# A change to a kernel

A Trainium2 kernel in raw Bass. Each change is traced through the code before it is run; then its result is given, and at the end why.

## The inputs

From the reference program:

~~~python
kernel_name = 'mk_flamingo_gated_d4_seqx_r4_9e7516'
~~~

The reference program's inputs, by name, type and shape:

~~~text
x: float32 [8, 112, 1024]
ctx_4096: float32 [8, 375, 1024]
g_xattn: float32 [4]
g_ffn: float32 [4]
L0_xattn_Wq: float32 [1536, 1024]
L0_xattn_Wk: float32 [384, 1024]
L0_xattn_Wv: float32 [384, 1024]
L0_xattn_Wo: float32 [1024, 1536]
L0_ffn_qweight: int8 [1024, 1024]
L0_ffn_wparams: float32 [1024]
L0_ffn_bias: float32 [1024]
L1_xattn_Wq: float32 [1024, 1024]
L1_xattn_bq: float32 [1024]
L1_xattn_Wk: float32 [1024, 1024]
L1_xattn_bk: float32 [1024]
L1_ffn_Wq: float32 [64, 1024]
L1_ffn_Wr: float32 [48, 64]
L1_ffn_aux_keys: float32 [256, 64]
L1_ffn_aux_values: float32 [256, 1024]
L1_ffn_Wvd: float32 [64, 1024]
L1_ffn_Wvu: float32 [1024, 64]
L1_ffn_Wu1: float32 [256, 1024]
L1_ffn_bu1: float32 [256]
L1_ffn_Wu2: float32 [1, 256]
L1_ffn_bu2: float32 [1]
L1_ffn_gate_w1: float32 []
L1_ffn_gate_bias: float32 []
L1_ffn_log_rel: float32 [256]
L2_xattn_Wq: float32 [1024, 1024]
L2_xattn_Wk: float32 [1024, 256]
L2_xattn_Wv: float32 [1024, 256]
L2_xattn_Wo: float32 [1024, 1024]
L2_ffn_w_gate_up: float32 [8192, 1024]
L2_ffn_w_down: float32 [1024, 4096]
L3_xattn_affine_w: float32 [16]
L3_xattn_affine_b: float32 [1]
L3_ffn_gate_w: float32 [8, 1024]
L3_ffn_lora_A: float32 [8, 64, 1024]
L3_ffn_lora_B: float32 [8, 1024, 64]
~~~

## The kernel

This version passes the check below. Parts that the changes do not touch are left out, as marked.

~~~python
from contextlib import ExitStack
import concourse.bass as bass
from concourse import mybir
F32 = mybir.dt.float32
BF16 = mybir.dt.bfloat16
FP8 = mybir.dt.float8e4
I8 = mybir.dt.int8
U32 = mybir.dt.uint32
ALU = mybir.AluOpType
ACT = mybir.ActivationFunctionType
AX = mybir.AxisListType.X
B, Q, D = 8, 112, 1024
CTX = 375
P = 128
KC = D // P
PAIRS = B // 2
# ... lines 17 to 24 left out
        self.full = [ctx.enter_context(nc.semaphore(f"bank_full{k}")) for k in range(8)]
        self.free = [ctx.enter_context(nc.semaphore(f"bank_free{k}")) for k in range(8)]
        self.used = [0] * 8
class Turns:
    def __init__(self, banks, order, rounds):
        self.banks, self.at, self.per = banks, {}, [0] * 8
        for name, k in order:
            self.at[name] = (k, self.per[k])
            self.per[k] += 1
        self.start = list(banks.used)
        for k in range(8):
            banks.used[k] += rounds * self.per[k]
    def tile(self, name):
        return self.banks.tile[self.at[name][0]]
    def full(self, name):
        return self.banks.full[self.at[name][0]]
    def free(self, name):
        return self.banks.free[self.at[name][0]]
    def count(self, name, turn):
        k, n = self.at[name]
        return turn * self.per[k] + (self.start[k] + n + 1)
class Scope:
# ... lines 47 to 50 left out
    def sb(self, name, shape, dt=F32):
        return self.ctx.enter_context(self.nc.sbuf_tensor(f"{self.stage}_{name}", shape, dt))
    def sem(self, name):
        self.sems.append(self.nc.alloc_semaphore(f"{self.stage}_{name}"))
        return self.sems[-1]
# ... lines 56 to 74 left out
class GatherBuffers:
    def __init__(self, nc, ctx, numbers, A):
        self.numbers, self.A = numbers, A
        self.whole = ctx.enter_context(nc.sbuf_tensor("gather_whole", [P, 16, 4096], FP8))
        flat = self.whole[:].rearrange("p u n -> p (u n)")
        self.spread = flat[:, 0:32768].bitcast(BF16).rearrange("p (c n) -> p c n", c=4)
# ... lines 81 to 95 left out
        self.identb = s.sb("identb", [P, P], BF16)
# ... lines 97 to 101 left out
def setup(nc, C, banks, g_xattn, g_ffn, masks):
    with ExitStack() as ctx:
# ... lines 104 to 120 left out
        def _(pe):
            for k in range(8):
                pe.sem_inc(banks.free[k], 1)
def stream_x(sp, x, x_in, x_out, x_loaded, x_done, x_stored):
    for s in range(2):
        sp.dma_start(x[:, s, :], x_in[s]).then_inc(x_loaded[s], 16)
    def store(b, p, s):
        sp.wait_ge(x_done, b + 1)
        sp.dma_start(x_out[b], x[:, s, :]).then_inc(x_stored[s], 16)
        sp.wait_ge(x_stored[s], p * 16 + 16)
# ... lines 131 to 140 left out
def stream_ahead(sp, x, z, x_in, x_out, x_loaded, z_loaded, x_done, x_stored, z_used, at_last):
    for s in range(2):
        sp.dma_start(x[:, s, :], x_in[s]).then_inc(x_loaded[s], 16)
    def pair(p, last):
# ... lines 145 to 150 left out
        for s in range(2):
            sp.wait_ge(x_done, p * 2 + (s + 1))
            sp.dma_start(x_out[p * 2 + s], x[:, s, :]).then_inc(x_stored[s], 16)
            sp.wait_ge(x_stored[s], p * 16 + 16)
# ... lines 155 to 186 left out
class Nearest:
# ... lines 188 to 197 left out
    def credits(self, dve):
        dve.sem_inc(self.xy_free, self.slots)
        dve.sem_inc(self.sq_free, len(self.work))
        dve.sem_inc(self.rank_stored, 16)
# ... lines 202 to 206 left out
    def begin(self, dve, b, slot, turn):
        dve.wait_ge(self.xy_loaded[slot], turn * 32 + 32)
# ... lines 209 to 217 left out
    def sort(self, dve, b, slot, i, k):
# ... lines 219 to 234 left out
        if i == n - 1:
            dve.sem_inc(self.xy_free, 1)
            dve.sem_inc(self.rank_ready, 1)
    def store(self, eng, b):
        t0, n = self.tiles[0], len(self.tiles)
        eng.wait_ge(self.rank_ready, b + 1)
        eng.dma_start(self.ranks[b][:, t0:t0 + n, :].rearrange("p t k -> p (t k)"), self.rank[:].rearrange("p t a k -> p (t a k)"))\
           .then_inc(self.rank_stored, 16)
# ... lines 243 to 253 left out
def quantised_ffn(nc, C, banks, gate, x_in, x_out, qweightT, wparams, bias, ahead):
# ... lines 255 to 257 left out
    with ExitStack() as ctx:
        s_ = Scope(nc, ctx, "qffn")
# ... lines 260 to 272 left out
        q_ready, qT_ready, bias_added, x_done, x_stored = (
            s_.sem(n) for n in ("q_ready", "qT_ready", "bias_added", "x_done", "x_stored"))
# ... lines 275 to 278 left out
        def _(sp):
# ... lines 280 to 289 left out
            for b in range(B):
                sp.wait_ge(x_done, b + 1)
                sp.dma_start(x_out[b], x[:, b, :]).then_inc(x_stored, 16)
                if b == 1:
                    sp.wait_ge(x_stored, 32)
                    ahead.load(sp, "z")
            sp.wait_ge(x_stored, 16 * B)
        @block.vector
        def _(dve):
# ... lines 299 to 326 left out
            def finished(b):
                dve.wait_ge(bias_added, b + 1)
                for n in range(2):
                    t = ("y", b, n)
                    dve.wait_ge(turns.full(t), turns.count(t, 0))
                    dve.scalar_tensor_tensor(out=turns.tile(t)[0:Q, :], in0=turns.tile(t)[0:Q, :], scalar=ascale[:, b, :],
                                             in1=wp[:, n * 512:(n + 1) * 512], op0=ALU.mult, op1=ALU.mult)
                dve.drain()
                for n in range(2):
                    t = ("y", b, n)
                    c = slice(n * 512, (n + 1) * 512)
                    op = dve.tensor_tensor(x[:, b, c], turns.tile(t)[0:Q, :], x[:, b, c], ALU.add)
                    op.then_inc(turns.free(t), 1)
                dve.drain().then_inc(x_done, 1)
# ... lines 341 to 376 left out
        def _(act):
# ... lines 378 to 383 left out
            def cast(i):
                act.copy(w[:, i * KP:(i + 1) * KP, :], w8[:, i * KP:(i + 1) * KP, :]).then_inc(w_cast, 1)
# ... lines 386 to 393 left out
            for b in range(B):
# ... lines 395 to 403 left out
                act.copy(qT[:, b % 2, :, :], o[:, 0:KC * Q].rearrange("p (k q) -> p k q", k=KC)).then_inc(turns.free(t), 1)
# ... lines 405 to 415 left out
def turn_rows(pe, C, turns, src, name, s, p, n=2):
# ... lines 417 to 423 left out
def copy_turned(act, turns, dst, name, s, p, ready, n=2):
# ... lines 425 to 438 left out
def plain_attention(nc, C, banks, gate, x_in, x_out, A, nearest, early, ahead):
    SCALE = float(D) ** -0.5
    with ExitStack() as ctx:
        s_ = Scope(nc, ctx, "plain")
# ... lines 443 to 455 left out
        x_stored = [s_.sem(f"x_stored{i}") for i in range(2)]
# ... lines 457 to 534 left out
        def _(act):
# ... lines 536 to 538 left out
            def pair(p, last):
# ... lines 540 to 570 left out
                points.store(act, p * 2 + 1)
                if not last:
# ... lines 573 to 577 left out
        def _(dve):
            for s in range(2):
                dve.sem_inc(ctx_free[s], 1)
            points.credits(dve)
            norm.in_place(dve, z, z_loaded, 0, z_ready)
            def pair(p, last):
# ... lines 584 to 607 left out
                if not last:
                    norm.in_place(dve, z, z_loaded, p + 1, z_ready)
                for s in range(2):
                    dve.wait_ge(x_loaded[s], p * 16 + 16)
                    for h in range(2):
                        t = ("o", s, h)
                        c = slice(h * 512, (h + 1) * 512)
# ... lines 615 to 620 left out
def memory_ffn(nc, C, banks, gate, x_in, x_out, A, early, ahead):
    BOT, RDIM, NSLOT, HU = 64, 48, 256, 256
    TAU_LOW, TAU_HIGH, EARLY_EXIT = 0.5, 2.0, 0.05
    with ExitStack() as ctx:
        s_ = Scope(nc, ctx, "mem")
# ... lines 626 to 653 left out
        max_ready, w_ready, wT_ready, v_ready, x_done, x_stored = (
            s_.sem(n) for n in ("max_ready", "w_ready", "wT_ready", "v_ready", "x_done", "x_stored"))
        order = [(("zT", 0, s, h), h) for s in range(2) for h in range(2)] + [(("query", 0), 2), (("hid", 0), 3), ("rk", 4), ("av", 5)]
        order += [("lsum", 6), (("rq", 0), 2)]
        for p in range(PAIRS):
            order += [(("scores", p, 0), 6), (("scores", p, 1), 7), (("learned", p), 3)]
            if p + 1 < PAIRS:
                order += [(("zT", p + 1, s, h), h) for s in range(2) for h in range(2)] + [(("query", p + 1), 2), (("hid", p + 1), 3)]
            order += [(("wT", p, 0), 4), (("wT", p, 1), 5), (("v", p), 7)]
            if p + 1 < PAIRS:
                order.append((("rq", p + 1), 2))
            order += [(("o", p, s, h), (4, 5, 0, 1)[2 * s + h]) for s in range(2) for h in range(2)]
        turns = Turns(banks, order, 1)
# ... lines 667 to 673 left out
        def _(sp):
# ... lines 675 to 678 left out
            for dst, src in tables:
                sp.dma_start(dst[:], src).then_inc(table_loaded, 16)
# ... lines 681 to 684 left out
            for b in range(B):
                sp.wait_ge(x_done, b + 1)
                sp.dma_start(x_out[b], x[b]).then_inc(x_stored, 16)
            sp.wait_ge(x_stored, 16 * B)
        @block.gpsimd
        def _(pool):
            for dst, src in small:
                pool.dma_start(dst[:], src).then_inc(small_loaded, 16)
        @block.tensor
        def _(pe):
            def turned(p):
                for s in range(2):
                    pe.wait_ge(z_ready, p * 2 + (s + 1))
                    zs = z[:, 2 * (p % 2) + s]
                    for h in range(2):
                        t = ("zT", p, s, h)
                        pe.wait_ge(turns.free(t), turns.count(t, 0))
                        for k in range(4):
                            c = (4 * h + k) * P
                            mm = pe.transpose(turns.tile(t)[:, k * Q:(k + 1) * Q], zs[:, c:c + P], C.ident[0:Q, 0:Q])
                        mm.then_inc(turns.full(t), 1)
# ... lines 706 to 784 left out
            turned(0)
# ... lines 786 to 790 left out
            for p in range(PAIRS):
                more = p + 1 < PAIRS
                scores(p)
                if more:
                    turned(p + 1)
# ... lines 796 to 805 left out
        def _(act):
            def turned(p):
                if p > 0:
                    act.wait_ge(turns.full(("hid", p - 1)), turns.count(("hid", p - 1), 0))
                for s in range(2):
                    for h in range(2):
                        t = ("zT", p, s, h)
                        act.wait_ge(turns.full(t), turns.count(t, 0))
                        act.activation(zT[:, 4 * h:4 * h + 4, s * Q:(s + 1) * Q], turns.tile(t)[:, 0:4 * Q].rearrange("p (k q) -> p k q", k=4),
                                       ACT.Copy).then_inc(turns.free(t), 1)
                    act.drain().then_inc(zT_ready, 1)
# ... lines 817 to 834 left out
            for dst, src in projections:
                act.dma_start(dst[:], src).then_inc(proj_loaded, 16)
            act.wait_ge(var_ready, 1)
            act.activation(std[:, 0:2], std[:, 0:2], ACT.Sqrt).then_inc(std_ready, 1)
            turned(0)
# ... lines 840 to 855 left out
            for p in range(PAIRS):
                more = p + 1 < PAIRS
                if more:
                    turned(p + 1)
# ... lines 860 to 878 left out
        def _(dve):
# ... lines 880 to 886 left out
            def variances(first, last):
                dve.drain()
                dve.tensor_scalar(std[:, first:last], mv[:, first:last, 1], EPS, None, ALU.add).then_inc(var_ready, 1)
            def coefficients(first, last, n):
                r = slice(first, last)
# ... lines 892 to 961 left out
            for p in range(PAIRS):
# ... lines 963 to 981 left out
                if p + 2 < PAIRS:
# ... lines 983 to 993 left out
                for s in range(2):
                    b = 2 * p + s
                    for h in range(2):
                        t = ("o", p, s, h)
                        c = slice(h * 512, (h + 1) * 512)
# ... lines 999 to 1003 left out
def latent_attention(nc, C, banks, gate, x_in, x_out, A, nearest):
    H, KV, HD = 16, 4, 96
    G = H // KV
    S = CTX + Q
# ... lines 1008 to 1011 left out
    with ExitStack() as ctx:
        s_ = Scope(nc, ctx, "latent")
# ... lines 1014 to 1016 left out
        hT = s_.sb("hT", [P, KC, S])
# ... lines 1018 to 1028 left out
        x_stored = [s_.sem(f"x_stored{i}") for i in range(2)]
# ... lines 1030 to 1032 left out
        max_ready, exp_ready, sum_ready, probs_ready, pT_ready, half_done, oT_ready, y_ready, x_done = (
            s_.sem(n) for n in ("max_ready", "exp_ready", "sum_ready", "probs_ready", "pT_ready", "half_done", "oT_ready",
# ... lines 1035 to 1039 left out
        turns = Turns(banks, order, B)
        block = ctx.enter_context(nc.Block())
        def every(eng, sequence):
            with eng.Fori(0, PAIRS - 1) as p:
                for s in range(2):
                    sequence(p, s, False)
            for s in range(2):
                sequence(PAIRS - 1, s, s == 1)
        @block.sync
        def _(sp):
            def load_x(b, s):
                sp.dma_start(x[:, s, :], x_in[b]).then_inc(x_loaded[s], 16)
            def load_rest(b):
                sp.wait_ge(hT_free, b + 1)
                sp.dma_start(hT[:, :, 0:CTX], A["ctxT"][b].rearrange("(k p) n -> p k n", p=P)).then_inc(ctx_loaded, 16)
# ... lines 1055 to 1059 left out
            def sequence(p, s, last):
                b = p * 2 + s
                if not last:
                    load_rest(b + 1)
                sp.wait_ge(x_done, b + 1)
                sp.dma_start(x_out[b], x[:, s, :]).then_inc(x_stored[s], 16)
                sp.wait_ge(x_stored[s], p * 16 + 16)
                if not isinstance(p, int):
                    load_x(b + 2, s)
            every(sp, sequence)
            points.stored(sp)
        @block.gpsimd
        def _(pool):
            pool.sem_inc(y_free, 1)
# ... lines 1074 to 1077 left out
            with pool.Fori(0, PAIRS) as p:
                for s in range(2):
                    for h in range(H):
                        pool.wait_ge(sum_ready, (p * 2 + s) * H + (h + 1))
                        pool.sem_inc(passed, 1)
# ... lines 1083 to 1087 left out
                    pool.sem_inc(y_free, 1)
        @block.tensor
        def _(pe):
# ... lines 1091 to 1096 left out
            def sequence(b):
# ... lines 1098 to 1100 left out
                for i in range(CTILES):
                    fill(("v", i), b, lambda k: hT[:, k, i * CT:(i + 1) * CT], lambda k: wv[:, k, :], CT, DK, KC)
                pe.wait_ge(zT_ready, b + 1)
                fill(("v", 3), b, lambda k: hT[:, k, CTX:S], lambda k: wv[:, k, :], Q, DK, KC)
                pe.wait_ge(wk_loaded, 16)
                for i in range(3):
                    fill(("k", i), b, lambda k: wk[:, k, i * P:(i + 1) * P], lambda k: hT[:, k, :], P, S, KC)
                pe.wait_ge(wq_loaded, 16)
                def queries(i):
                    t = ("qT", i)
                    pe.wait_ge(turns.free(t), turns.count(t, b))
                    for c in range(3):
                        for k in range(KC):
                            mm = pe.matmul(turns.tile(t)[:, c * Q:(c + 1) * Q], wq[:, k, (3 * i + c) * P:(3 * i + c + 1) * P],
                                           hT[:, k, CTX:S], start=(k == 0), stop=(k == KC - 1))
# ... lines 1116 to 1119 left out
                def outputs(i):
# ... lines 1121 to 1128 left out
                    mm.then_inc(turns.full(t) if half else half_done, 1)
# ... lines 1130 to 1166 left out
            with pe.Fori(0, B) as b:
                sequence(b)
        @block.scalar
        def _(act):
# ... lines 1171 to 1173 left out
            def sequence(p, s, last):
                b = p * 2 + s
                def empty(t, dst, src, scale=1.0):
                    act.wait_ge(turns.full(t), turns.count(t, b))
                    act.activation(dst, src, ACT.Copy, scale=scale).then_inc(turns.free(t), 1)
                copy_turned(act, turns, hT[:, :, CTX:S], "zT", 0, b, zT_ready)
# ... lines 1180 to 1194 left out
                def queries(i):
# ... lines 1196 to 1204 left out
                    if i == 3:
                        act.sem_inc(hT_free, 1)
# ... lines 1207 to 1229 left out
                points.store(act, b)
                outputs(KV - 2)
                if not last:
# ... lines 1233 to 1235 left out
                if not last:
# ... lines 1237 to 1241 left out
            every(act, sequence)
        @block.vector
        def _(dve):
            dve.sem_inc(hT_free, 1)
            points.credits(dve)
            def begun(b, slot, turn):
                dve.wait_ge(x_loaded[slot], turn * 16 + 16)
# ... lines 1249 to 1254 left out
            def sequence(p, s, last):
                b = p * 2 + s
                for i in range(2, 5):
                    points.sort(dve, b, 0, i, (5 * s + i) % 2)
                for step in range(H + 3):
                    h = step
                    if h < H:
                        t = ("S", h)
                        dve.wait_ge(turns.full(t), turns.count(t, b))
                        dve.tensor_reduce(nmax[:, h:h + 1], turns.tile(t)[0:Q, 0:S], AX, ALU.max, negate=True)\
                           .then_inc(max_ready, 1)
                    h = step - 1
                    if 0 <= h < H:
                        dve.wait_ge(exp_ready, b * H + (h + 1))
                        dve.reciprocal(rsum[:, h:h + 1], rsum[:, h:h + 1]).then_inc(sum_ready, 1)
                    h = step - 3
                    if h >= 0:
                        i = h // 2
                        t = ("pT", h)
                        dve.wait_ge(turns.full(t), turns.count(t, b))
                        if h % 2 == 0 and i >= 2:
                            if i % 2 == 0:
                                dve.wait_ge(half_done, b * KV + (i // 2))
                            else:
                                dve.wait_ge(turns.full(("o", i // 2 - 1)), turns.count(("o", i // 2 - 1), b))
                        dve.tensor_copy(pT[0:CT, i % 2, 0:3, h % 2, :], turns.tile(t)[0:CT, 0:3 * Q].rearrange("p (k q) -> p k q", k=3))
                        dve.tensor_copy(pT[0:Q, i % 2, 3, h % 2, :], turns.tile(t)[0:Q, 3 * Q:4 * Q]).then_inc(turns.free(t), 1)
                        dve.drain().then_inc(pT_ready, 1)
                if not last:
                    begun(b + 1, 1 - s, p + s)
            every(dve, sequence)
def grouped_attention(nc, C, banks, gate, x_in, x_out, A, wall, scales, codes, early, nearest, numbers, spare):
    HD, QUADS = 32, 8
# ... lines 1288 to 1292 left out
    PLAN = [([("k0", 0, 4)], ["w0"], [("k0", 4, 6)], [("k0", 6, 8), "w1", "o"]),
# ... lines 1294 to 1300 left out
    with ExitStack() as ctx:
        s_ = Scope(nc, ctx, "grouped")
# ... lines 1303 to 1324 left out
        x_stored = [s_.sem(f"x_stored{i}") for i in range(2)]
# ... lines 1326 to 1354 left out
        for g in range(BEGIN, END):
            first, middle, ahead, last = PLAN[g % QUADS]
            def uses(items):
                for item in items:
# ... lines 1359 to 1363 left out
                    elif t[0] == "qT":
                        order.extend([(("qT", t[1], i), 6 + i) for i in range(2)])
                    elif t[0] == "o":
# ... lines 1367 to 1373 left out
            uses(first)
# ... lines 1375 to 1380 left out
            uses(last)
        turns = Turns(banks, order, 1)
# ... lines 1383 to 1386 left out
        def _(sp):
# ... lines 1388 to 1405 left out
            for b in range(-1, B + 1):
# ... lines 1407 to 1419 left out
                if b >= 1:
                    sp.wait_ge(x_done, b)
                    sp.dma_start(x_out[b - 1], x[:, (b - 1) % 2, :]).then_inc(x_stored[(b - 1) % 2], 16)
                    if b + 1 < B:
                        sp.wait_ge(x_stored[(b - 1) % 2], (b - 1) // 2 * 16 + 16)
# ... lines 1425 to 1440 left out
            for i in range(2):
                sp.wait_ge(x_stored[i], 16 * PAIRS)
                sp.wait_ge(code_stored[i], 32 * 3 * PAIRS)
        @block.tensor
        def _(pe):
# ... lines 1446 to 1454 left out
            def do(items, g):
                for item in items:
# ... lines 1457 to 1462 left out
                    elif kind == "w":
# ... lines 1464 to 1466 left out
                        for k in range(KC):
                            mm = pe.transpose(o[:, k * P:(k + 1) * P], rounded[:, i % 2, k * P:(k + 1) * P], C.identb[:])
                        mm.then_inc(turns.full(t), 1)
                    elif kind == "k":
# ... lines 1471 to 1475 left out
                    elif kind == "v":
                        chunks(t, item, lambda k: cT[n % 2][:, k, i * CT:(i + 1) * CT], lambda k: wv[:, k, :], CT, DKV)
                    elif kind == "zT":
                        pe.wait_ge(z_ready, n + 1)
                        turn_rows(pe, C, turns, z, "zT", n, 0)
                    elif kind == "q":
                        pe.wait_ge(zT_ready, n + 1)
                        chunks(t, item, lambda k: zT[:, k, :], lambda k: wq[:, k, i * 512:(i + 1) * 512], Q, 512)
                    elif kind == "qT":
# ... lines 1485 to 1489 left out
            def scored(g):
# ... lines 1491 to 1494 left out
                for j in range(4):
                    t = ("S", g, j)
                    r = slice(j * HD, (j + 1) * HD)
# ... lines 1498 to 1500 left out
            def turned(g, k):
                t = ("pT", g, k)
                if k == 0:
                    pe.wait_ge(probs_ready, 4 * g + 4)
                pe.wait_ge(turns.free(t), turns.count(t, 0))
                for j in range(4):
                    mm = pe.transpose(turns.tile(t)[0:CT, j * Q:(j + 1) * Q], pr[:, g % 2, j, k * CT:(k + 1) * CT], C.ident[0:Q, 0:Q])
                mm.then_inc(turns.full(t), 1)
# ... lines 1509 to 1522 left out
            for g in range(BEGIN, END):
                first, middle, ahead, last = PLAN[g % QUADS]
# ... lines 1525 to 1528 left out
                do(first, g)
                if 0 <= g - 1 < N:
                    turned(g - 1, 0)
                    turned(g - 1, 1)
                do(middle, g)
                do(ahead, g)
                if 0 <= g - 1 < N:
                    turned(g - 1, 2)
                do(last, g)
        @block.scalar
        def _(act):
            def empty(t, dst, src, scale=1.0):
                act.wait_ge(turns.full(t), turns.count(t, 0))
                act.activation(dst, src, ACT.Copy, scale=scale).then_inc(turns.free(t), 1)
            def do(items, g):
                for item in items:
# ... lines 1545 to 1550 left out
                    elif kind == "w":
# ... lines 1552 to 1557 left out
                        act.copy(o, turns.tile(t)[:].bitcast(BF16).rearrange("p (k c) -> p k c", c=P), saturate=False)\
# ... lines 1559 to 1561 left out
                    elif kind == "k":
                        empty(t, kT[:, n % 2, i, :], turns.tile(t)[:, 0:CTX])
                        act.drain().then_inc(k_ready, 1)
                    elif kind == "v":
# ... lines 1566 to 1568 left out
                    elif kind == "zT":
                        copy_turned(act, turns, zT, "zT", n, 0, zT_ready)
                    elif kind == "q":
# ... lines 1572 to 1574 left out
                    elif kind == "qT":
# ... lines 1576 to 1595 left out
            for g in range(BEGIN, END):
                first, middle, ahead, last = PLAN[g % QUADS]
# ... lines 1598 to 1604 left out
                do(first, g)
# ... lines 1606 to 1609 left out
                do(last, g)
# ... lines 1611 to 1618 left out
        def _(dve):
# ... lines 1620 to 1628 left out
            def scaled(u):
                slot, m = u % 2, 4 if u % 3 < 2 else 1
                sc, rs = scale[:, slot, 0:m], rscale[:, slot, 0:m]
                if m == 1:
                    dve.tensor_reduce(sc, part[:], AX, ALU.max)
                    dve.drain()
                divide(dve, sc, rs, 7.0)
                dve.tensor_scalar(sc, sc, 1e-8, None, ALU.max)
                dve.drain()
                dve.reciprocal(rs, sc)
# ... lines 1639 to 1672 left out
            def result(n, i):
                t = ("y", n, i)
                c = slice(i * 512, (i + 1) * 512)
# ... lines 1676 to 1682 left out
            def numbered():
# ... lines 1684 to 1690 left out
                for b in range(B):
                    one = slice(b * P, (b + 1) * P)
# ... lines 1693 to 1700 left out
            for g in range(BEGIN, END):
                first, middle, ahead, last = PLAN[g % QUADS]
# ... lines 1703 to 1720 left out
                rounded_for(last, g)
# ... lines 1722 to 1728 left out
def hadamard_ffn(nc, C, banks, gate, x_in, x_out, A, scales, codes, gather, early):
    F, NF, STEPS = 4096, 32, 8
    G = NF // STEPS
    with ExitStack() as ctx:
        s_ = Scope(nc, ctx, "ffn")
        wgu, wd = gather.whole, s_.sb("wd", [P, 8, F], FP8)
        sgu, sd = s_.sb("sgu", [P, 16, 4]), s_.sb("sd", [P, 8, 4])
        had = s_.sb("had", [P, P])
        sdb = s_.sb("sdb", [Q, D])
        x, z = s_.sb("x", [Q, 2, D]), s_.sb("z", [Q, D])
        ha, hb = s_.sb("ha", [Q, F]), s_.sb("hb", [Q, F])
        y = s_.sb("y", [Q, 512])
        q, hq = s_.sb("q", [Q, D], BF16), s_.sb("hq", [Q, F], BF16)
        qT, hqT = s_.sb("qT", [P, KC, Q], BF16), s_.sb("hqT", [P, NF, Q], BF16)
        h = s_.sb("h", [P, NF, Q])
        gs, sl, us = (s_.sb(n, [P, 2, G, Q]) for n in ("gs", "sl", "us"))
        sxb = s_.sb("sxb", [P, Q])
        rsx, rsh, sx, sh = (*(s_.sb(n, [Q, 1]) for n in ("rsx", "rsh")), *(s_.sb(n, [Q, 2]) for n in ("sx", "sh")))
# ... lines 1747 to 1751 left out
        x_stored = [s_.sem(f"x_stored{i}") for i in range(2)]
        q_ready, qT_ready, gs_ready, sl_ready, us_ready, h_ready = (
            s_.sem(n) for n in ("q_ready", "qT_ready", "gs_ready", "sl_ready", "us_ready", "h_ready"))
        ha_ready, ha_free, hq_ready, hqT_ready, x_done = (
            s_.sem(n) for n in ("ha_ready", "ha_free", "hq_ready", "hqT_ready", "x_done"))
        prep = Turns(banks, [(("sd", i), 6 + i) for i in range(2)], 1)
        order = [("xT", 0), ("sx", 1)]
        for j in range(STEPS):
# ... lines 1760 to 1766 stand in the diff
            with eng.Fori(0, PAIRS - 2) as p:
                for s in range(2):
                    sequence(p * 2 + (1 + s), 1 - s, p + s, False, True, True)
            for b in range(B - 3, B):
                sequence(b, b % 2, b // 2, False, b + 1 < B, b + 2 < B)
        @block.sync
        def _(sp):
            sp.dma_start(z[:], x_in[0]).then_inc(z_loaded, 16)
# ... lines 1775 to 1781 left out
            sp.dma_start(wd[:].bitcast(U32), codes[16:24].rearrange("u p w -> p u w")).then_inc(wd_loaded, 16)
# ... lines 1783 to 1786 left out
            def store(b, slot, turn):
                sp.wait_ge(x_done, b + 1)
                sp.dma_start(x_out[b], x[:, slot, :]).then_inc(x_stored[slot], 16)
                sp.wait_ge(x_stored[slot], turn * 16 + 16)
            def sequence(b, slot, turn, first, gate_up, quantise):
                if quantise:
                    sp.wait_ge(q_ready, b + 2)
                    sp.dma_start(z[:], x_in[b + 2]).then_inc(z_loaded, 16)
                if not first:
                    store(b - 1, 1 - slot, turn + (slot - 1))
                    if gate_up:
                        sp.dma_start(x[:, 1 - slot, :], x_in[b + 1]).then_inc(x_loaded[1 - slot], 16)
# ... lines 1799 to 1805 stand in the diff
                t = "xT"
                pe.wait_ge(q_ready, b + 1)
                pe.wait_ge(ahead.free(t), ahead.count(t, b))
                o = ahead.tile(t)[:].bitcast(BF16)
                for k in range(KC):
                    mm = pe.transpose(o[:, k * Q:(k + 1) * Q], q[:, k * P:(k + 1) * P], C.identb[0:Q, 0:Q])
                mm.then_inc(ahead.full(t), 1)
                t = "sx"
                pe.wait_ge(ahead.free(t), ahead.count(t, b))
                pe.matmul(ahead.tile(t)[:, 0:Q], sx[:, slot:slot + 1].broadcast_to([Q, P]), C.ident[0:Q, 0:Q], start=True, stop=True)\
                  .then_inc(ahead.full(t), 1)
            def gate_and_up(b, between=lambda j: None):
                pe.wait_ge(qT_ready, b + 1)
                for j in range(STEPS):
                    between(j)
                    for name, u0 in (("g", 0), ("u", 8)):
                        t = (name, j)
                        pe.wait_ge(ahead.free(t), ahead.count(t, b))
                        pe.sem_inc(passed, 1)
# ... lines 1825 to 1841 left out
            def turned(b, tiles):
                pe.wait_ge(hq_ready, b + 1)
                for i in tiles:
                    t = ("hT", i)
                    pe.wait_ge(behind.free(t), behind.count(t, b))
                    o = behind.tile(t)[:].bitcast(BF16)
                    for c in range(8):
                        mm = pe.transpose(o[:, c * Q:(c + 1) * Q], hq[:, (8 * i + c) * P:(8 * i + c + 1) * P], C.identb[0:Q, 0:Q])
                    mm.then_inc(behind.full(t), 1)
            def down(b, i):
                if i == 0:
                    pe.wait_ge(hqT_ready, b + 1)
                t = ("y", i)
                pe.wait_ge(behind.free(t), behind.count(t, b))
                pe.sem_inc(passed, 1)
                for c in range(NF):
# ... lines 1858 to 1864 stand in the diff
                    pe.wait_ge(turns.free(t), turns.count(t, b))
# ... lines 1866 to 1871 stand in the diff
                    entered(b + 1, 1 - slot)
                if not first:
# ... lines 1874 to 1888 stand in the diff
                act.wait_ge(ahead.full("xT"), ahead.count("xT", b))
                act.copy(qT[:], ahead.tile("xT")[:].bitcast(BF16)[:, 0:KC * Q].rearrange("p (k q) -> p k q", k=KC))\
                   .then_inc(ahead.free("xT"), 1)
                act.wait_ge(ahead.full("sx"), ahead.count("sx", b))
                if not isinstance(b, int) or b > 0:
                    act.wait_ge(gs_ready, b * STEPS)
                act.activation(sxb[:], ahead.tile("sx")[:, 0:Q], ACT.Copy).then_inc(ahead.free("sx"), 1)
                act.drain().then_inc(qT_ready, 1)
            def gate_and_up(b, quantise):
                for j in range(STEPS):
                    if j == STEPS - 1 and quantise:
# ... lines 1900 to 1909 left out
                    act.sem_inc(passed, 1)
# ... lines 1911 to 1919 left out
            for i in range(2):
                t = ("sd", i)
                act.wait_ge(prep.full(t), prep.count(t, 0))
                act.activation(sdb[:, i * 512:(i + 1) * 512], prep.tile(t)[0:Q, :], ACT.Copy,
                               scale=C.gates[0:Q, gate:gate + 1]).then_inc(prep.free(t), 1)
            act.drain().then_inc(sdb_ready, 1)
            def turned(b, tiles):
                for i in tiles:
                    t = ("hT", i)
                    act.wait_ge(behind.full(t), behind.count(t, b))
                    act.copy(hqT[:, 8 * i:8 * i + 8, :], behind.tile(t)[:].bitcast(BF16)[:, 0:8 * Q].rearrange("p (c q) -> p c q", c=8))\
                       .then_inc(behind.free(t), 1)
                if 3 in tiles:
                    act.drain().then_inc(hqT_ready, 1)
            def sequence(b, slot, turn, first, gate_up, quantise):
                act.wait_ge(ha_free, b + 1)
                for i in range(8):
# ... lines 1937 to 1942 stand in the diff
                if gate_up:
                    entered(b + 1)
                if not first:
                    turned(b - 1, (2, 3))
# ... lines 1947 to 1953 stand in the diff
        def _(pool):
            def product(b, j):
                pool.wait_ge(sl_ready, b * STEPS + (j + 1))
                pool.wait_ge(us_ready, b * STEPS + (j + 1))
                pool.tensor_tensor(h[:, G * j:G * j + G, :], sl[:, j % 2], us[:, j % 2], ALU.mult).then_inc(h_ready, 1)
            for j in range(STEPS):
                product(0, j)
            def sequence(b, slot, turn, first, gate_up, quantise):
                if gate_up:
                    for j in range(STEPS):
                        product(b + 1, j)
            rounds(pool, sequence)
# ... lines 1966 to 1971 left out
        def _(dve):
            def reduced(src, scale, rscale, unit=None):
                dve.tensor_reduce(scale, src, AX, ALU.max, apply_absolute_value=True)
                dve.drain()
                divide(dve, scale, rscale, 7.0)
                if unit is not None:
                    dve.tensor_scalar(scale, scale, 2.0 ** -6, unit, ALU.mult, ALU.mult)
                    dve.drain()
                dve.tensor_scalar(scale, scale, 1e-8, None, ALU.max)
                dve.drain()
                dve.reciprocal(rscale, scale)
                dve.drain()
                if unit is not None:
                    dve.tensor_scalar(rscale, rscale, 2.0 ** -6, unit, ALU.mult, ALU.mult)
                    dve.drain()
            def integers(dst, src, rscale):
                dve.tensor_scalar(src, src, rscale, MAGIC, ALU.mult, ALU.add)
                dve.drain()
                return dve.tensor_scalar(dst, src, MAGIC, 7.0, ALU.subtract, ALU.min)
# ... lines 1991 to 1993 left out
            def quantised(b, slot):
                norm.scale(dve, z[:], z[:], 0, b)
                dve.drain()
                if not isinstance(b, int) or b > 0:
                    dve.wait_ge(ahead.full("sx"), ahead.count("sx", b - 1))
                reduced(z[:], sx[:, slot:slot + 1], rsx[:])
                integers(q[:], z[:], rsx[:]).then_inc(q_ready, 1)
            def step(b, j):
                t = ("g", j)
                if j == 0:
                    dve.wait_ge(qT_ready, b + 1)
                dve.wait_ge(ahead.full(t), ahead.count(t, b))
                if j >= 2 or not isinstance(b, int) or b > 0:
                    dve.wait_ge(h_ready, b * STEPS + (j - 1))
# ... lines 2008 to 2016 stand in the diff
            statistics(0)
            quantised(0, 0)
            dve.wait_ge(sgu_loaded, 16)
            for j in range(STEPS):
                if j == STEPS - 1:
                    statistics(1)
# ... lines 2023 to 2045 stand in the diff
                dve.sem_inc(ha_free, 1)
                reduced(hb[:], sh[:, slot:slot + 1], rsh[:], sx[:, slot:slot + 1])
                if gate_up:
                    step(b + 1, 5)
                if not first:
                    finished(b - 1, 1 - slot, turn + (slot - 1), 0)
                if gate_up:
                    step(b + 1, 6)
                if quantise:
                    statistics(b + 2)
                if gate_up:
                    step(b + 1, 7)
                if not first:
                    t = ("hT", 3)
                    dve.wait_ge(behind.full(t), behind.count(t, b - 1))
# ... lines 2061 to 2071 stand in the diff
    RA, ROWS, AR = R * NA, CH + NA, KC * R
    U = B * K
    NE, RANK = 8, 64
    RE = NE * RANK
    ROUNDS = U + 12 + 22
    with ExitStack() as ctx:
        s_ = Scope(nc, ctx, "points")
        s_.sems += early.loaded.values()
        rest_x, z = s_.sb("x", [Q, B - 1, D]), s_.sb("z", [Q, 2, NA * CH])
# ... lines 2081 to 2083 left out
        count, penalty, bias = consts[:, 8:9], consts[:, 9:9 + RA], consts[:, 72:73]
# ... lines 2085 to 2089 left out
        spread, onehot = gather.spread, s_.sb("onehot", [P, 3, D], BF16)
# ... lines 2091 to 2099 left out
        h, hT = s_.sb("h", [Q, RE]), s_.sb("hT", [P, RE // P, Q])
# ... lines 2101 to 2105 left out
        flat_ready, flat_stored, x_stored, zeroed = (s_.sem(n) for n in ("flat_ready", "flat_stored", "x_stored", "zeroed"))
# ... lines 2107 to 2116 left out
        for u in range(ROUNDS):
# ... lines 2118 to 2120 left out
            if k % 4 == 1 and 1 < u <= U + 1:
                order.append((("turn", u // 4 - 1), 3))
# ... lines 2123 to 2128 left out
            for m, t in steps(u):
# ... lines 2130 to 2135 left out
                if t == 13:
                    order.append((("hT", m, 0), 5))
# ... lines 2138 to 2140 left out
        turns = Turns(banks, order, 1)
# ... lines 2142 to 2153 left out
        def _(pe):
# ... lines 2155 to 2173 left out
            def turned(i):
                t = ("turn", i)
                pe.wait_ge(val_ready, 4 * i + 4)
                pe.wait_ge(turns.free(t), turns.count(t, 0))
                for j in range(4):
                    mm = pe.transpose(turns.tile(t)[0:AR, j * P:(j + 1) * P], val[:, (4 * i + j) % K].rearrange("p r t -> p (r t)"),
                                      C.ident[:])
                mm.then_inc(turns.full(t), 1)
# ... lines 2182 to 2196 left out
            def experts(m, t):
# ... lines 2198 to 2208 left out
                if t == 13:
                    pe.wait_ge(h_ready, m + 1)
                    turn_rows(pe, C, turns, h, "hT", m, 0, n=1)
                if t == 15:
                    pe.wait_ge(hT_ready, m + 1)
                if 15 <= t < 19:
                    i = (t - 15) // 2
                    k = (t - 15) % 2 * 2
                    part_of(("o", m, i), hT, lambda k: bT[:, k, i * 512:(i + 1) * 512], [k, k + 1], 512)
            pe.wait_ge(wsel_ready, 1)
            tabled(0)
            for u in range(ROUNDS):
# ... lines 2221 to 2223 left out
                if k % 4 == 1 and 1 < u <= U + 1:
                    turned(u // 4 - 1)
# ... lines 2226 to 2232 left out
        def _(act):
            def turned(i):
                t = ("turn", i)
                act.wait_ge(turns.full(t), turns.count(t, 0))
                op = act.activation(flat[:, i // 4 % 2, :, i % 4 * 4:i % 4 * 4 + 4],
                                    turns.tile(t)[0:AR, :].rearrange("a (j n) -> a n j", j=4), ACT.Copy)
                op.then_inc(turns.free(t), 1)
                if i % 4 == 3:
                    b = i // 4
                    act.drain().then_inc(flat_ready, 1)
                    act.wait_ge(flat_ready, b + 1)
                    act.dma_start(flat_dram[b % 2], flat[:, b % 2].rearrange("a n k -> a (n k)")).then_inc(flat_stored, 16)
# ... lines 2245 to 2248 left out
            def scaled(out, src, i, n, ready):
                act.wait_ge(shift_ready, n + 1)
                act.activation(out, src, ACT.Identity, bias=shift[:, i, :], scale=norm.rstd[:, i, :]).then_inc(ready, 1)
            def experts(m, t):
# ... lines 2253 to 2263 left out
                if t == 14:
                    copy_turned(act, turns, hT, "hT", m, 0, hT_ready, n=1)
                if t == 21:
                    act.wait_ge(x_done, m + 1)
                    act.dma_start(x_out[m], x[m]).then_inc(x_stored, 16)
# ... lines 2269 to 2273 left out
            for u in range(ROUNDS):
# ... lines 2275 to 2277 left out
                if k % 4 == 1 and 1 < u <= U + 1:
                    turned(u // 4 - 1)
# ... lines 2280 to 2287 left out
            act.wait_ge(x_stored, 16 * B)
        @block.vector
        def _(dve):
# ... lines 2291 to 2314 left out
            def marked(u):
# ... lines 2316 to 2319 left out
                dve.tensor_scalar(onehot[0:ROWS, u % 3], spread[0:ROWS, c, k % 4 * D:(k % 4 + 1) * D], count[0:ROWS], None, ALU.is_equal)\
                   .then_inc(onehot_ready, 1)
            def kept(u):
                b, k = u // K, u % K
                t = ("look", u)
                if k % 4 == 0 and b >= 1:
                    v = ("turn", 4 * (b - 1) + k // 4)
# ... lines 2327 to 2363 left out
            def experts(m, t):
# ... lines 2365 to 2381 left out
                if t in (18, 20):
                    g = ("o", m, (t - 18) // 2)
                    c = slice((t - 18) * 256, (t - 18) * 256 + 512)
# ... lines 2385 to 2470 left out
def program(nc, A, x_in, x_out):
    with ExitStack() as ctx:
        banks = Banks(nc, ctx)
        C = Consts(nc, ctx)
        setup(nc, C, banks, A["g_xattn"], A["g_ffn"], A)
# ... lines 2476 to 2483 left out
        latent_attention(nc, C, banks, 0, x[0], x[1], A, idx)
        with ExitStack() as one:
            mem = early(one, "mem", {"x": ([Q, 2, D], [x[3][b] for b in range(2)])}, wu1T="L1_ffn_Wu1T")
            with ExitStack() as two:
                plain = early(two, "plain", {"z": ([Q, 2, D], [x[2][b] for b in range(2)])}, wq="L1_xattn_WqT", wk="L1_xattn_Wk")
                quantised_ffn(nc, C, banks, 4, x[1], x[2], A["L0_ffn_qweightT"], A["L0_ffn_wparams"], A["L0_ffn_bias"], plain)
                plain_attention(nc, C, banks, 1, x[2], x[3], A, idx, plain, mem)
            with ExitStack() as two:
                grouped = early(two, "grouped", {"ctx0": ([P, KC, CTX], A["ctxT"][0].rearrange("(k p) n -> p k n", p=P))},
                                wk="L2_xattn_Wk", wv="L2_xattn_Wv", wq="L2_xattn_Wq", wo="L2_xattn_Wo")
                memory_ffn(nc, C, banks, 5, x[3], x[4], A, mem, grouped)
                grouped_attention(nc, C, banks, 2, x[4], x[5], A, A["L2_weights"], scales, codes, grouped, idx, numbers, mem.sb)
        with ExitStack() as two:
            gather = GatherBuffers(nc, two, numbers, A)
            points = early(two, "points", {"x0": ([Q, D], x[6][0]), "consts": ([P, 73], A["L3_gather_consts"]),
                                           "gT": ([P, KC, 8], fold(A["L3_ffn_gate_wT"]))})
            hadamard_ffn(nc, C, banks, 6, x[5], x[6], A, scales, codes, gather, points)
            gather_experts(nc, C, banks, 3, 7, x[6], x_out, A, gather, points)
# ... lines 2502 to 2511 left out
~~~

## The check

Each version is built for the chip and then run in the instruction-level simulator with its race detector on. The run must end, and the outputs must be finite and agree with the reference within bounds. A version can fail by a data race, a semaphore race, a deadlock, NaN or inf, wrong values, a read of memory that it has not written, or a refusal by the build. The simulator fills memory that was never written with NaN and refuses most reads of bytes that still belong to an earlier tile. The race detector takes semaphore waits and drains, with what follows from them, as order. Queue order serves between TensorE's matmuls and transposes, except in the row-tile case below; on another engine it does not order a compute instruction's write after an earlier compute instruction's read, whatever the distance. It also counts as data races, when nothing orders them, two engines on one PSUM bank and 32-partition quadrant, reads included; two matmuls from different row tiles of one tiling mode into one bank and quadrant; and two Pool instructions in which different Q7 cores both read or both write the same 16 partitions, the cores being counted from each operand's start partition. A wait on an engine's compute instruction covers its earlier compute instructions. Most reads of SBUF or PSUM bytes last written under another tensor's name are refused, padding included.

## Change 1, to the kernel above

~~~diff
--- before.py
+++ after.py
@@ -1760,7 +1760,9 @@
             order += [(("g", j), 2 * (j % 2)), (("u", j), 2 * (j % 2) + 1)]
         ahead = Turns(banks, order, B)
         turns = Turns(banks, [(("h", i), 4 + i % 2) for i in range(8)], B)
-        behind = Turns(banks, [(("hT", i), 6 + i % 2) for i in range(4)] + [(("y", i), 6 + i) for i in range(2)], B)
+        behind = Turns(banks, [(("hT", i), 6 + i % 2) for i in range(4)] + [(("y", i), 6 + i) for i in range(2)], B - 1)
+        tail = Turns(banks, [(("hT", i), 4 + i % 2) for i in range(4)] + [(("y", i), 2 + i) for i in range(2)], 1)
+        ha_part, hq_part, hqT_part, half_done = (s_.sem(n) for n in ("ha_part", "hq_part", "hqT_part", "half_done"))
         block = ctx.enter_context(nc.Block())
         def rounds(eng, sequence):
             sequence(0, 0, 0, True, True, True)
@@ -1799,7 +1801,11 @@
                 if gate_up and not quantise:
                     early.load(sp)
             rounds(sp, sequence)
-            store(B - 1, 1, PAIRS - 1)
+            for i in range(2):
+                c = slice(i * 512, (i + 1) * 512)
+                sp.wait_ge(half_done, i + 1)
+                sp.dma_start(x_out[B - 1][:, c], x[:, 1, c]).then_inc(x_stored[1], 16)
+            sp.wait_ge(x_stored[1], PAIRS * 16 + 16)
         @block.tensor
         def _(pe):
             def entered(b, slot):
@@ -1858,7 +1864,7 @@
                     mm = pe.matmul(behind.tile(t)[0:Q, :], hqT[:, c, :], wd[:, 4 * i:4 * i + 4, c * P:(c + 1) * P],
                                    start=(c == 0), stop=(c == NF - 1))
                 mm.then_inc(behind.full(t), 1)
-            def sequence(b, slot, turn, first, gate_up, quantise):
+            def spread(b):
                 for i in range(8):
                     t = ("h", i)
                     pe.wait_ge(h_ready, b * STEPS + (i + 1))
@@ -1866,6 +1872,9 @@
                     for c in range(4):
                         mm = pe.matmul(turns.tile(t)[0:Q, c * P:(c + 1) * P], h[:, 4 * i + c, :], had[:], start=True, stop=True)
                     mm.then_inc(turns.full(t), 1)
+            def sequence(b, slot, turn, first, gate_up, quantise):
+                if gate_up:
+                    spread(b)
                 if not first:
                     turned(b - 1, (0, 1))
                 if gate_up:
@@ -1874,15 +1883,31 @@
                     turned(b - 1, (2, 3))
                 if gate_up:
                     gate_and_up(b + 1, lambda j: down(b - 1, 0) if j == 4 and not first else None)
+                    if not quantise:
+                        spread(b + 1)
                     if not first:
                         down(b - 1, 1)
                 else:
                     for i in range(2):
                         down(b - 1, i)
             rounds(pe, sequence)
-            turned(B - 1, range(4))
+            for i in range(4):
+                t = ("hT", i)
+                pe.wait_ge(hq_part, i + 1)
+                pe.wait_ge(tail.free(t), tail.count(t, 0))
+                o = tail.tile(t)[:].bitcast(BF16)
+                for c in range(8):
+                    mm = pe.transpose(o[:, c * Q:(c + 1) * Q], hq[:, (8 * i + c) * P:(8 * i + c + 1) * P], C.identb[0:Q, 0:Q])
+                mm.then_inc(tail.full(t), 1)
             for i in range(2):
-                down(B - 1, i)
+                t = ("y", i)
+                pe.wait_ge(tail.free(t), tail.count(t, 0))
+                for c in range(NF):
+                    if i == 0 and c % 8 == 0:
+                        pe.wait_ge(hqT_part, c // 8 + 1)
+                    mm = pe.matmul(tail.tile(t)[0:Q, :], hqT[:, c, :], wd[:, 4 * i:4 * i + 4, c * P:(c + 1) * P],
+                                   start=(c == 0), stop=(c == NF - 1))
+                mm.then_inc(tail.full(t), 1)
         @block.scalar
         def _(act):
             def entered(b):
@@ -1937,6 +1962,8 @@
                     t = ("h", i)
                     act.wait_ge(turns.full(t), turns.count(t, b))
                     act.activation(ha[:, i * 512:(i + 1) * 512], turns.tile(t)[0:Q, :], ACT.Copy).then_inc(turns.free(t), 1)
+                    if not gate_up and i % 2 == 1:
+                        act.drain().then_inc(ha_part, 1)
                 act.drain().then_inc(ha_ready, 1)
                 if not first:
                     turned(b - 1, (0, 1))
@@ -1947,7 +1974,12 @@
                 if gate_up:
                     gate_and_up(b + 1, quantise)
             rounds(act, sequence)
-            turned(B - 1, range(4))
+            for i in range(4):
+                t = ("hT", i)
+                act.wait_ge(tail.full(t), tail.count(t, 0))
+                act.copy(hqT[:, 8 * i:8 * i + 8, :], tail.tile(t)[:].bitcast(BF16)[:, 0:8 * Q].rearrange("p (c q) -> p c q", c=8))\
+                   .then_inc(tail.free(t), 1)
+                act.drain().then_inc(hqT_part, 1)
         def sides(k):
             return (ha, hb) if k % 2 == 0 else (hb, ha)
         @block.gpsimd
@@ -2008,9 +2040,9 @@
                 dve.tensor_tensor(gs[:, j % 2], ahead.tile(t)[:, 0:G * Q].rearrange("p (i n) -> p i n", i=G),
                                   sxb[:].unsqueeze(1).broadcast_to([P, G, Q]), ALU.mult).then_inc(ahead.free(t), 1)
                 dve.drain().then_inc(gs_ready, 1)
-            def butterfly(b, k):
+            def butterfly(k, columns=slice(0, F)):
                 src, dst = sides(k)
-                sa, sc = (v[:].rearrange("q (m two c) -> q m two c", two=2, c=P << k) for v in (src, dst))
+                sa, sc = (v[:, columns].rearrange("q (m two c) -> q m two c", two=2, c=P << k) for v in (src, dst))
                 dve.tensor_tensor(sc[:, :, 0], sa[:, :, 0], sa[:, :, 1], ALU.add)
                 dve.tensor_tensor(sc[:, :, 1], sa[:, :, 0], sa[:, :, 1], ALU.subtract)
             dve.sem_inc(ha_free, 1)
@@ -2023,23 +2055,30 @@
                 step(0, j)
             quantised(1, 1)
             dve.wait_ge(sdb_ready, 1)
-            def finished(b, slot, turn, i):
+            def finished(b, slot, turn, i, last=False):
                 if i == 0:
                     dve.wait_ge(x_loaded[slot], turn * 16 + 16)
                 t = ("y", i)
                 c = slice(i * 512, (i + 1) * 512)
-                dve.wait_ge(behind.full(t), behind.count(t, b))
-                dve.scalar_tensor_tensor(out=y[:], in0=behind.tile(t)[0:Q, :], scalar=sh[:, slot:slot + 1], in1=sdb[:, c],
-                                         op0=ALU.mult, op1=ALU.mult).then_inc(behind.free(t), 1)
+                if last:
+                    dve.wait_ge(tail.full(t), tail.count(t, 0))
+                    dve.scalar_tensor_tensor(out=y[:], in0=tail.tile(t)[0:Q, :], scalar=sh[:, slot:slot + 1], in1=sdb[:, c],
+                                             op0=ALU.mult, op1=ALU.mult).then_inc(tail.free(t), 1)
+                else:
+                    dve.wait_ge(behind.full(t), behind.count(t, b))
+                    dve.scalar_tensor_tensor(out=y[:], in0=behind.tile(t)[0:Q, :], scalar=sh[:, slot:slot + 1], in1=sdb[:, c],
+                                             op0=ALU.mult, op1=ALU.mult).then_inc(behind.free(t), 1)
                 dve.drain()
                 dve.tensor_tensor(x[:, slot, c], x[:, slot, c], y[:], ALU.add)
                 dve.drain()
-                if i == 1:
+                if last:
+                    dve.sem_inc(half_done, 1)
+                elif i == 1:
                     dve.sem_inc(x_done, 1)
             def sequence(b, slot, turn, first, gate_up, quantise):
                 dve.wait_ge(ha_ready, b + 1)
                 for k in range(5):
-                    butterfly(b, k)
+                    butterfly(k)
                     if gate_up:
                         step(b + 1, k)
                     dve.drain()
@@ -2061,11 +2100,33 @@
                 integers(hq[:], hb[:], rsh[:]).then_inc(hq_ready, 1)
                 if quantise:
                     quantised(b + 2, slot)
-                if not first:
+                if not first and quantise:
                     finished(b - 1, 1 - slot, turn + (slot - 1), 1)
-            rounds(dve, sequence)
+            def last_sequence():
+                dve.drain()
+                for i in range(4):
+                    columns = slice(i * 1024, (i + 1) * 1024)
+                    dve.wait_ge(ha_part, i + 1)
+                    for k in range(3):
+                        butterfly(k, columns)
+                        dve.drain()
+                    if i == 2:
+                        finished(B - 3, 1, PAIRS - 2, 1)
+                for k in range(3, 5):
+                    butterfly(k)
+                    dve.drain()
+                reduced(hb[:], sh[:, 1:2], rsh[:], sx[:, 1:2])
+                finished(B - 2, 0, PAIRS - 1, 0)
+                t = ("hT", 3)
+                dve.wait_ge(behind.full(t), behind.count(t, B - 2))
+                for i in range(4):
+                    columns = slice(i * 1024, (i + 1) * 1024)
+                    integers(hq[:, columns], hb[:, columns], rsh[:]).then_inc(hq_part, 1)
+                finished(B - 2, 0, PAIRS - 1, 1)
+            rounds(dve, lambda b, slot, turn, first, gate_up, quantise:
+                   sequence(b, slot, turn, first, gate_up, quantise) if gate_up else last_sequence())
             for i in range(2):
-                finished(B - 1, 1, PAIRS - 1, i)
+                finished(B - 1, 1, PAIRS - 1, i, True)
 def gather_experts(nc, C, banks, gate, gate_ffn, x_in, x_out, A, gather, early):
     K, R, CH = 16, Q // 16, 114
     NA = -(-D // CH)
~~~

### Trace

1. Hunks in order.
 - `behind` shrinks to `B - 1` rounds. A `tail` of one round is added: hT on banks 4/5, y on banks 2/3. Four semaphores are new.
 - SP: the last store becomes two column halves gated by `half_done`.
 - PE: the h loop becomes `spread(b)`, and `spread(B-1)` moves into iteration 6. The ending uses `tail`, `hq_part` and `hqT_part`.
 - ACT: `ha_part` per two h tiles; tail copies with `hqT_part`.
 - DVE: `butterfly(k, columns)`, `finished(..., last)`, the guard `if not first and quantise`, and `last_sequence`.

2. Bank counts. `count` gives `turn * per[k] + (start[k] + n + 1)`, and setup puts 1 into each free semaphore. `ahead` and `turns` take 8 rounds: bank 2 gets 4 uses a round, bank 4 gets 4. `behind` takes 7 rounds of 3 uses on banks 6 and 7 (hT0, hT2, y0 / hT1, hT3, y1). `tail` is built last, so start[4] includes all 32 h uses and start[2] all 32 g uses. PE's `tail.free(t)` wait on bank 4 is therefore met only after ACT frees the last h tile of batch 7, and on bank 2 only after DVE's step(7,7). Tail increments: hT fulls by PE and frees by ACT, 2 per bank; y fulls by PE and frees by DVE, 1 per bank. These equal what `banks.used` gained, so the next stage's start values agree. Is any `behind` count asked with b = 7? The printed uses reach `b - 1` = 6 at most, or `B - 2`. Counts are consistent.

3. Calls by `rounds`: b=0, the Fori for 1 to 4, then 5 (gate_up, quantise), 6 (gate_up only), 7 (neither). PE spreads 0..6 each at the top, and 7 inside iteration 6 through `if not quantise`. Each batch is spread once, in order.

4. Could `spread(7)` ahead of `down(5, 1)` stall? It waits on h_ready up to 64, from Pool's product(7,7). That needs sl and us of batch 7, from gate_and_up(7) and DVE's step(7,7). DVE reaches step 7 after `finished(5, 1, 2, 0)`, which needs down(5,0), issued at j == 4 inside gate_and_up(7). Nothing there needs down(5,1). From i=2 on, spread(7) needs ACT to free banks 4/5 in its iteration 7. ACT there waits `ha_free` at 8: one initial credit plus seven from sequences 0..6, the last posted after the butterflies of b=6. ACT passes, empties all eight h tiles, and PE proceeds.

5. The moved `finished(5, 1, 2, 1)`. For b=6 the old call had slot 1 and turn 3 + (0 - 1) = 2; the new one is `finished(B - 3, 1, PAIRS - 2, 1)`, the same. It runs after ha_part reaches 3 and waits y1 of batch 5 on bank 7, filled by down(5,1). Its free lets hT1 of batch 6 go ahead in PE iteration 7. ACT posts ha_part before its `turned(6, (0, 1))`, so there is no cycle. x_done becomes 6; SP's store(5) then loads x_in[7] into slot 1, which only finished(7) needs, and that waits `x_loaded[1]` at 64. `sh[:, 1]` is still batch 5's, since `reduced` for batch 7 comes later.

6. `ha` in pieces. ACT writes 512 columns per i and, after odd i, drains and increments `ha_part`; DVE waits i + 1 before columns [1024i, 1024i+1024). Do k = 0..2 stay inside a piece? Blocks span 2·(128<<k) = 256, 512, 1024, so 1024 divides evenly with m = 4, 2, 1. k=0 goes ha to hb, k=1 hb to ha, k=2 ha to hb; ACT is meanwhile writing other columns of `ha`. Then k=3 (blocks of 2048) and k=4 (4096) run whole, ending in hb as before. Drains follow each k, and the opening drain covers the `integers` of batch 6, which used hb.

7. Is `ha` free when ACT writes batch 7? Remaining DVE work of iteration 6 uses hb, rsh and hq. The `ha_free` credit closes it.

8. `last_sequence` from `reduced`: the sh[:,1:2] and sx[:,1:2] slots match b=7; sx slot 1 was set by quantised(7, 1) in iteration 5. `finished(6, 0, 3, 0)` waits y0 of batch 6, which needs hqT_ready 7 from ACT's turned(6,(2,3)), which needs PE's transposes of hq(6), already published by hq_ready 7. No wait there leads back to batch 7's hq.

9. Reuse of hq. DVE overwrites it in four parts after waiting hT3's full for batch 6, the last of the transposes that read it. A wait on a PE compute instruction covers earlier PE compute instructions, so all four transposes are done. The hq write-after-write against batch 6 is separated by many drains. Each `hq_part` increment sits on the op that wrote 1024 columns; PE reads exactly columns (8i..8i+7)·128. Good.

10. Reuse of hqT. ACT's tail copy could overrun PE's down(6,1) reads. The copy waits tail.full of hT i, and that transpose follows down(6,0) and down(6,1) on PE; the Trainium skill's TensorE page has matmuls complete in program order. Closed. PE's y0 waits `hqT_part` c//8 + 1 before c = 0, 8, 16, 24, each posted after an ACT drain; y1 follows all four.

11. PSUM neighbours. Eight bf16 transposes of 112 columns take 1792 bytes of bank 4 or 5, even and contiguous. y takes 512 fp32, one bank. ACT's reads and PE's writes on 4/5 are ordered by full and free; DVE's on 2/3 likewise. The y matmuls clear bits with start at c = 0, and no other group is open on those banks. The DVE op has one PSUM input, which is legal by the PSUM page.

12. The tail `down` omits `pe.sem_inc(passed, 1)`. No printed line waits on `passed`, and other PE groups such as `turned` and `spread` put waits directly before the instruction. Its declaration is left out, so nothing can be charged to the omission.

13. Final store. `finished(7, 1, 3, i, True)` increments `half_done` after a drain; SP stores columns c while DVE works on the other 512. x_stored[1] has 48 from batches 1, 3, 5; two stores add 32, and the wait is `PAIRS * 16 + 16` = 80, the exact total, so shared counting cannot pass early. x_done ends at 7, as store(6) needs. y is rewritten only after the drain behind its reader. `integers` in pieces touches disjoint hb columns and reads an rsh that was drained.

14. Weighing. No fault was met in order, counts or slots. The riskiest new access is ACT's tail write of hqT while PE may still read batch 6's; `act.wait_ge(tail.full(t), tail.count(t, 0))` with PE order closes it. Second is the early spread(7), closed by `ha_free` at 8. What is left is the unseen purpose of `passed`. The forecast is a pass.

Verdict before the run: it passes the check (chance of passing: 88 in 100).

### Result

The version passed the check. It also gave the right result on a Trainium2 chip.

## Why change 1 passed

A near version failed with a data race:

~~~text
RaceCondition: Single-core race (core 0)
WRITE(ffn_hb) without proper synchronization with prior op READ(ffn_hb) which is DVE instruction #2741, but this WRITE is only synchronized with DVE instructions through #2740.
Prior Instruction I-20431 : DVE TensorScalarPtr out=[dt.bfloat16@ffn_hq_set:[[4096, 112], [1, 4096]]] in=[dt.float32@ffn_hb_set:[[4096, 112], [1, 4096]], 12582912, 7] op0=AluOpType.subtract reverse0=False op1=AluOpType.min reverse1=False apply_transpose=False is_tensor_scalar_addr=False is_scalar_tensor_tensor=False is_tensor_tensor_scan=False negate_second_output=False  update:S[ffn_hq_ready]++1
[cut]
~~~

From that version to this one:

~~~diff
--- before.py
+++ after.py
@@ -1761,5 +1761,5 @@
         ahead = Turns(banks, order, B)
         turns = Turns(banks, [(("h", i), 4 + i % 2) for i in range(8)], B)
-        behind = Turns(banks, [(("hT", i), 6 + i % 2) for i in range(4)] + [(("y", i), 6 + i) for i in range(2)], B)
+        behind = Turns(banks, [(("hT", i), 6 + i % 2) for i in range(4)] + [(("y", i), 6 + i) for i in range(2)], B - 1)
         tail = Turns(banks, [(("hT", i), 4 + i % 2) for i in range(4)] + [(("y", i), 2 + i) for i in range(2)], 1)
         ha_part, hq_part, hqT_part, half_done = (s_.sem(n) for n in ("ha_part", "hq_part", "hqT_part", "half_done"))
@@ -2104,4 +2104,5 @@
                     finished(b - 1, 1 - slot, turn + (slot - 1), 1)
             def last_sequence():
+                dve.drain()
                 for i in range(4):
                     columns = slice(i * 1024, (i + 1) * 1024)
~~~

The weakest place is the start of `last_sequence`. Batch 6's `integers(hq[:], hb[:], rsh[:])` reads all 4096 columns of `hb`. The next Vector work on that buffer is `butterfly(0, columns)`, which writes `hb` from `ha`.

In the earlier kernel `finished(b - 1, 1 - slot, turn + (slot - 1), 1)` and its two `dve.drain()` calls stood between them for batch 6. The guard `if not first and quantise` removes that call there. `dve.wait_ge(ha_part, i + 1)` orders nothing here, since the scalar engine's gate, `ha_free`, is posted before the read.

The opening `dve.drain()` alone restores the order. Without it the near version's message names the read of `ffn_hb` by the op that updates `ffn_hq_ready`, instruction #2741, with the write ordered only through #2740. The writing instruction is not printed; likely it is the first butterfly's add.

The rule is the checker's, from the text: outside TensorE, queue order does not order a compute instruction's write after an earlier compute instruction's read.

The other differing line, `B` against `B - 1` in `behind`, does not explain this message. With `B`, `banks.used` for banks 6 and 7 would gain 24 while only 21 frees arrive, so a later stage's wait on those banks could hang; the near run had `B`, but its printed message shows only the race.

The trace in hindsight. The forecast was right. Step 6 decided it: "the opening drain covers the `integers` of batch 6, which used hb" is exactly what the near version lacked.

Recounted and agreeing: 32 uses on bank 4, h_ready 64, ha_free 8, blocks 256 to 4096, x_stored 48 + 32 = 80.

Step 14 named the `hqT` write as riskiest, while the near run broke on `hb`. Step 12 rested on left-out lines about `passed`; the result settles that omitting it in the tail breaks nothing in this run. Step 4's early `spread(7)` did not stall.

To carry over. When a change guards out or moves a call on the Vector engine, list the drains inside it and check which earlier read and later write of one buffer they were separating; a wait on another engine helps only if that engine's increment comes after the read.
